# A change to a kernel

A Trainium2 kernel in raw Bass. Each change is traced through the code before it is run; then its result is given, and at the end why.

## The reference

~~~python
import numpy as np
import jax
import jax.numpy as jnp
def _softmax(x, axis=-1):
    return jax.nn.softmax(x, axis=axis)
def _gelu(x):
    return jax.nn.gelu(x, approximate=True)
def _silu(x):
    return jax.nn.silu(x)
def _sigmoid(x):
    return jax.nn.sigmoid(x)
def _layernorm(x, axis=-1, eps=1e-05):
    m = jnp.mean(x, axis=axis, keepdims=True)
    v = jnp.var(x, axis=axis, keepdims=True)
    return (x - m) / jnp.sqrt(v + eps)
def _scatter_add(tgt, idx, src, axis=0):
    return tgt.at[idx].add(src)
def _segment_sum(src, seg, n):
    return jax.ops.segment_sum(src, seg, n)
kernel_name = 'mk_rec_standalone_d1_rec_r8_12985b'
def setup_inputs(seed: int=0):
    np.random.seed(seed)
    _w = jnp.asarray
    def _rec_inputs():
        import jax
        import jax.numpy as jnp
        _rk = jax.random.key(seed)
        r_ids = jax.random.randint(jax.random.fold_in(_rk, 1), (512, 32, 20), 0, 12500, jnp.int32)
        r_lengths = jax.random.randint(jax.random.fold_in(_rk, 2), (512, 32), 0, 21, jnp.int32)
        return (r_ids, r_lengths)
    r_ids, r_lengths = _rec_inputs()
    def _L0_rec_setup():
        import jax, jax.numpy as jnp
        import numpy as np
        B, F, V, L, E = (512, 32, 12500, 20, 64)
        key = jax.random.key(seed)
        k1, k2, k3 = jax.random.split(key, 3)
        ids = jax.random.randint(k1, (B, F, L), 0, V, dtype=jnp.int64)
        lengths = jax.random.randint(k2, (B, F), 0, L + 1, dtype=jnp.int64)
        tables = jax.random.normal(k3, (F, V, E), dtype=jnp.float32) * 0.02
        return {'ids': ids, 'lengths': lengths, 'tables': tables}
    _L0_rec_all = _L0_rec_setup()
    _L0_rec_in = {k: v for k, v in _L0_rec_all.items() if k in ('tables',)}
    del _L0_rec_all
    return {'r_ids': r_ids, 'r_lengths': r_lengths, 'L0_rec_tables': _L0_rec_in['tables']}
def reference(r_ids, r_lengths, L0_rec_tables):
    import jax
    import jax.numpy as jnp
    def _L0_rec_ref(ids, lengths, tables):
        import jax, jax.numpy as jnp
        import numpy as np
        B, F, V, L, E = (512, 32, 12500, 20, 64)
        F_, V_, E_ = tables.shape
        Bq, _, L_ = ids.shape
        flat = tables.reshape(F_ * V_, E_)
        offs = jnp.arange(F_, dtype=ids.dtype)[None, :, None] * V_
        emb = flat[ids + offs]
        mask = (jnp.arange(L_) < lengths[..., None]).astype(emb.dtype)
        pooled = jnp.einsum('bfle,bfl->bfe', emb, mask)
        out = pooled.reshape(Bq, F_ * E_)
        return jnp.nan_to_num(out)
    y = _L0_rec_ref(r_ids, r_lengths, L0_rec_tables)
    return y
_drawn_inputs = setup_inputs
def setup_inputs(seed=0):
    import zlib
    import numpy as np
    out = dict(_drawn_inputs(seed))
    spreads = {}
    factors = {}
    for name, (base, spread) in spreads.items():
        noise = np.random.default_rng([zlib.crc32(name.encode()), seed]).standard_normal(out[name].shape)
        drawn = base * np.exp(spread * noise) if base else spread * noise
        out[name] = jnp.asarray(drawn.astype(out[name].dtype))
    for name, factor in factors.items():
        out[name] = (out[name] * factor).astype(out[name].dtype)
    return out
~~~

## The kernel

This version passes the check below.

~~~python
from contextlib import ExitStack
import concourse.bass as bass
from concourse import mybir
P = 128
SLOTS = 4
SKIP = 1 << 22
FMAX = 3.4028234663852886e38
ALU = mybir.AluOpType
F32 = mybir.dt.float32
I32 = mybir.dt.int32
AX_X = mybir.AxisListType.X
def build_embedding_bag(nc, ids, lengths, tables, out):
    B, F, L = ids.shape
    _, V, E = tables.shape
    BLOCKS = B // P
    TILES = BLOCKS * F
    STEPS = TILES // SLOTS
    assert B % P == 0 and F % SLOTS == 0 and F * V + SKIP < 1 << 24
    table_rows = tables.rearrange("f v e -> (f v) e")
    ids_rows = ids.rearrange("(k p) f l -> p k (f l)", p=P)
    length_rows = lengths.rearrange("(k p) f -> p k f", p=P)
    out_rows = out.rearrange("(k p) n -> k p n", p=P)
    with ExitStack() as ctx:
        def sb(name, shape, dt):
            return ctx.enter_context(nc.sbuf_tensor(name, shape, dt))
        def sem(name):
            return ctx.enter_context(nc.semaphore(name))
        id_tile = sb("id_tile", [P, BLOCKS, F * L], I32)
        len_tile = sb("len_tile", [P, BLOCKS, F], I32)
        first_row = sb("first_row", [P, F, L], I32)
        position = sb("position", [P, F, L], I32)
        masked = sb("masked", [P, F, L], I32)
        row_of = sb("row_of", [P, TILES, L], I32)
        row_now = sb("row_now", [P, SLOTS, L], I32)
        rows = sb("rows", [P, SLOTS, L * E], F32)
        pooled = sb("pooled", [P, BLOCKS, F * E], F32)
        clamped = sb("clamped", [P, F * E], F32)
        is_number = sb("is_number", [P, F * E], I32)
        result = sb("result", [P, BLOCKS, F * E], F32)
        ids_in = sem("ids_in")
        lengths_in = sem("lengths_in")
        iotas_done = sem("iotas_done")
        index_step = sem("index_step")
        buffer_ready = [sem(f"buffer_ready{s}") for s in range(SLOTS)]
        rows_in = [sem(f"rows_in{s}") for s in range(SLOTS)]
        fill_begun = sem("fill_begun")
        pooled_done = sem("pooled_done")
        clean_step = sem("clean_step")
        block_done = sem("block_done")
        stored = sem("stored")
        block = ctx.enter_context(nc.Block())
        @block.sync
        def _(sp):
            sp.dma_start(id_tile[:], ids_rows).then_inc(ids_in, 16)
            sp.dma_start(len_tile[:], length_rows).then_inc(lengths_in, 16)
            for k in range(BLOCKS):
                sp.wait_ge(block_done, k + 1)
                sp.dma_start(out_rows[k], result[:, k, :]).then_inc(stored, 16)
            sp.wait_ge(stored, 16 * BLOCKS)
        @block.gpsimd
        def _(pool):
            nc.gpsimd.iota(first_row[:], pattern=[[V, F], [0, L]], base=0, channel_multiplier=0).then_inc(iotas_done, 1)
            nc.gpsimd.iota(position[:], pattern=[[0, F], [1, L]], base=0, channel_multiplier=0).then_inc(iotas_done, 1)
            last_row = pool.to_reg(F * V - 1)
            with pool.Fori(0, STEPS) as step:
                for s in range(SLOTS):
                    pool.wait_ge(buffer_ready[s], step + 1)
                    pool.sem_inc(fill_begun, 1)
                    for l in range(L):
                        nc.gpsimd.indirect_dma_start(
                            out=rows[:, s, l * E:(l + 1) * E], out_offset=None, in_=table_rows,
                            in_offset=bass.IndirectOffsetOnAxis(ap=row_now[:, s, l:l + 1], axis=0),
                            bounds_check=last_row, oob_is_err=False).then_inc(rows_in[s], 16)
        @block.vector
        def _(dve):
            dve.wait_ge(iotas_done, 2)
            dve.wait_ge(ids_in, 16)
            dve.wait_ge(lengths_in, 16)
            n = 0
            for k in range(BLOCKS):
                idx = row_of[:, k * F:(k + 1) * F, :]
                lens = len_tile[:, k, :].unsqueeze(2).to_broadcast([P, F, L])
                nc.vector.tensor_tensor(masked[:], position[:], lens, ALU.is_ge).then_inc(index_step, 1)
                nc.vector.tensor_tensor(idx, id_tile[:, k, :].rearrange("p (f l) -> p f l", l=L), first_row[:],
                                        ALU.add).then_inc(index_step, 1)
                n += 2
                dve.wait_ge(index_step, n)
                nc.vector.scalar_tensor_tensor(out=idx, in0=masked[:], scalar=float(SKIP), in1=idx,
                                               op0=ALU.mult, op1=ALU.add).then_inc(index_step, 1)
                n += 1
                dve.wait_ge(index_step, n)
            for s in range(SLOTS):
                nc.vector.memset(rows[:, s, :], 0.0).then_inc(index_step, 1)
                n += 1
                dve.wait_ge(index_step, n)
                nc.vector.tensor_copy(row_now[:, s, :], row_of[:, s, :]).then_inc(buffer_ready[s], 1)
            def pool_tile(step, s):
                t = step * SLOTS + s
                dve.wait_ge(rows_in[s], (step + 1) * 16 * L)
                nc.vector.tensor_reduce(
                    out=pooled[:].rearrange("p k (f e) -> p (k f) e", e=E)[:, bass.ds(t, 1), :].rearrange("p a e -> p (a e)"),
                    in_=rows[:, s, :].rearrange("p (l e) -> p e l", e=E), axis=AX_X, op=ALU.add).then_inc(pooled_done, 1)
                dve.wait_ge(pooled_done, t + 1)
            with dve.Fori(0, STEPS - 1) as step:
                for s in range(SLOTS):
                    pool_tile(step, s)
                    nc.vector.memset(rows[:, s, :], 0.0).then_inc(index_step, 1)
                    dve.wait_ge(index_step, step * SLOTS + (n + s + 1))
                    nc.vector.tensor_copy(row_now[:, s, :],
                                          row_of[:, bass.ds((step + 1) * SLOTS + s, 1), :].rearrange("p a l -> p (a l)")
                                          ).then_inc(buffer_ready[s], 1)
            for s in range(SLOTS):
                pool_tile(STEPS - 1, s)
            c = 0
            for k in range(BLOCKS):
                nc.vector.memset(result[:, k, :], 0.0).then_inc(clean_step, 1)
                nc.vector.tensor_scalar(clamped[:], pooled[:, k, :], FMAX, -FMAX, ALU.min, ALU.max).then_inc(clean_step, 1)
                nc.vector.tensor_tensor(is_number[:], pooled[:, k, :], pooled[:, k, :], ALU.is_equal).then_inc(clean_step, 1)
                c += 3
                dve.wait_ge(clean_step, c)
                nc.vector.copy_predicated(result[:, k, :], is_number[:], clamped[:]).then_inc(block_done, 1)
                dve.wait_ge(block_done, k + 1)
_INS = ["r_ids", "r_lengths", "L0_rec_tables"]
def kernel(**inputs):
    import numpy as _np
    import concourse.bacc as _bacc
    from concourse import mybir as _mybir
    from concourse.bass_utils import run_bass_kernel_spmd as _run
    nc = _bacc.Bacc("TRN2", target_bir_lowering=False, num_devices=1)
    arrays, args = {}, []
    for name in _INS:
        a = _np.ascontiguousarray(inputs[name])
        arrays[f"in_{name}_dram"] = a
        args.append(nc.dram_tensor(f"in_{name}_dram", a.shape, _mybir.dt.from_np(a.dtype), kind="ExternalInput").ap())
    B, F, _ = inputs["r_ids"].shape
    E = inputs["L0_rec_tables"].shape[2]
    out = nc.dram_tensor("out_0_dram", (B, F * E), _mybir.dt.float32, kind="ExternalOutput").ap()
    build_embedding_bag(nc, *args, out)
    r = _run(nc, [arrays], core_ids=[0])
    return r.results[0]["out_0_dram"]
~~~

## The check

Each version is built for the chip and then run in the instruction-level simulator with its race detector on. The run must end, and the outputs must be finite and agree with the reference within bounds. A version can fail by a data race, a semaphore race, a deadlock, NaN or inf, wrong values, a read of memory that it has not written, or a refusal by the build. The simulator fills memory that was never written with NaN and refuses most reads of bytes that still belong to an earlier tile.

## Change 1, to the kernel above

~~~diff
--- before.py
+++ after.py
@@ -2,139 +2,447 @@
 import concourse.bass as bass
 from concourse import mybir
 P = 128
-SLOTS = 4
+M = 20
+ROUNDS = 4
+TRIO = 3
+GROUP = 2 * TRIO
+SETS = 3
+CHUNKS = 7
+PER_CHUNK = 6
+SLOTS = 3
+CLEAN = 256
+LAG = 2
 SKIP = 1 << 22
 FMAX = 3.4028234663852886e38
+MAGIC = 12582912.0
 ALU = mybir.AluOpType
+ACT = mybir.ActivationFunctionType
 F32 = mybir.dt.float32
+F16 = mybir.dt.float16
+BF16 = mybir.dt.bfloat16
 I32 = mybir.dt.int32
 AX_X = mybir.AxisListType.X
-def build_embedding_bag(nc, ids, lengths, tables, out):
+def geometry(B, V):
+    J = -(-V // P)
+    HALF = B // 2
+    return J, HALF, 1 + CHUNKS * PER_CHUNK
+def build_embedding_bag(nc, ids, lengths, tables, lookup_ids, lookup_lengths, lookup_place, ramps, fold, out):
     B, F, L = ids.shape
     _, V, E = tables.shape
+    J, HALF, GROUPS = geometry(B, V)
+    G = F - M
     BLOCKS = B // P
-    TILES = BLOCKS * F
-    STEPS = TILES // SLOTS
-    assert B % P == 0 and F % SLOTS == 0 and F * V + SKIP < 1 << 24
+    FPR = M // ROUNDS
+    PHASES = 2 * FPR
+    WIDE = J * TRIO
+    JC = J // CHUNKS
+    CE = JC * E
+    PADDED = GROUPS * GROUP
+    PIECES = G * E // CLEAN
+    assert BLOCKS == ROUNDS and M % ROUNDS == 0 and J % CHUNKS == 0 and JC % 2 == 0 and G % SLOTS == 0
+    assert HALF + 2 * E <= 512 and PADDED >= HALF and TRIO * L <= 64 and WIDE <= 512 and HALF <= 256 and 2 * E == P
+    assert (M - 1) * V + J * P <= F * V and F * V + SKIP < 1 << 24
     table_rows = tables.rearrange("f v e -> (f v) e")
-    ids_rows = ids.rearrange("(k p) f l -> p k (f l)", p=P)
-    length_rows = lengths.rearrange("(k p) f -> p k f", p=P)
     out_rows = out.rearrange("(k p) n -> k p n", p=P)
+    half_rows = out.rearrange("(h k p) n -> h p k n", h=2, p=P)
     with ExitStack() as ctx:
         def sb(name, shape, dt):
             return ctx.enter_context(nc.sbuf_tensor(name, shape, dt))
+        def psum(name, shape, dt):
+            return ctx.enter_context(nc.psum_tensor(name, shape, dt))
         def sem(name):
             return ctx.enter_context(nc.semaphore(name))
-        id_tile = sb("id_tile", [P, BLOCKS, F * L], I32)
-        len_tile = sb("len_tile", [P, BLOCKS, F], I32)
-        first_row = sb("first_row", [P, F, L], I32)
-        position = sb("position", [P, F, L], I32)
-        masked = sb("masked", [P, F, L], I32)
-        row_of = sb("row_of", [P, TILES, L], I32)
+        counts = [sb(f"counts{h}", [P, J, PADDED], BF16) for h in range(2)]
+        table = sb("table", [P, 2, J * E], F32)
+        low = sb("low", [P, J * E], BF16)
+        onehot_p = sb("onehot_p", [P, SETS, P], BF16)
+        onehot_j = sb("onehot_j", [P, SETS, WIDE], BF16)
+        ramp = sb("ramp", [P, P + WIDE], F16)
+        place = sb("place", [P, 2], F32)
+        p_of = sb("p_of", [P, M * 2 * GROUPS], F32)
+        j_of = sb("j_of", [P, M * 2 * GROUPS], F32)
+        folder = sb("folder", [P, E], F32)
+        sums_sb = sb("sums_sb", [P, 2, HALF], F32)
+        clean = sb("clean", [P, 2, 2 * E], F32)
+        row_of = sb("row_of", [P, BLOCKS * G + SLOTS, L], I32)
         row_now = sb("row_now", [P, SLOTS, L], I32)
         rows = sb("rows", [P, SLOTS, L * E], F32)
-        pooled = sb("pooled", [P, BLOCKS, F * E], F32)
-        clamped = sb("clamped", [P, F * E], F32)
-        is_number = sb("is_number", [P, F * E], I32)
-        result = sb("result", [P, BLOCKS, F * E], F32)
-        ids_in = sem("ids_in")
-        lengths_in = sem("lengths_in")
+        gathered = sb("gathered", [P, G * E], F32)
+        gathered_clean = sb("gathered_clean", [P, G * E], F32)
+        zero = sb("zero", [P, CLEAN], F32)
+        is_nan = sb("is_nan", [P, CLEAN], I32)
+        N = M * 2 * GROUPS
+        scratch = counts[1][:].rearrange("p a b -> p (a b)").bitcast(I32)
+        at = [0]
+        def piece(n, dt=I32):
+            at[0] += n
+            v = scratch[:, at[0] - n:at[0]]
+            return v if dt == I32 else v.bitcast(dt)
+        look_id, look_len = piece(N), piece(N)
+        work_a, work_b = piece(N, F32), piece(N, F32)
+        id_tile = piece(BLOCKS * G * L).rearrange("p (k n) -> p k n", k=BLOCKS)
+        len_tile = piece(BLOCKS * G).rearrange("p (k n) -> p k n", k=BLOCKS)
+        first_row = piece(G * L).rearrange("p (f l) -> p f l", l=L)
+        position = piece(G * L).rearrange("p (f l) -> p f l", l=L)
+        masked = piece(G * L).rearrange("p (f l) -> p f l", l=L)
+        pairs = [psum(f"pairs{s}", [P, 2, 512], F32) for s in range(SETS)]
+        bank = [psum(f"bank{h}", [P, 512], F32) for h in range(2)]
+        sums = [b[:, 0:HALF] for b in bank]
+        folded = [b[:, HALF:HALF + 2 * E] for b in bank]
+        inputs_in = sem("inputs_in")
+        lookups_in = sem("lookups_in")
+        gather_in = sem("gather_in")
         iotas_done = sem("iotas_done")
-        index_step = sem("index_step")
+        table_in = [sem(f"table_in{c}") for c in range(CHUNKS)]
+        table_landed = sem("table_landed")
+        onehots_ready = [sem(f"onehots_ready{s}") for s in range(SETS)]
+        counted = [sem(f"counted{s}") for s in range(SETS)]
+        set_free = [sem(f"set_free{s}") for s in range(SETS)]
+        rest_done = sem("rest_done")
+        parts_ready = sem("parts_ready")
+        table_used = sem("table_used")
+        sums_done = sem("sums_done")
+        sums_saved = sem("sums_saved")
+        folded_done = sem("folded_done")
+        folded_read = sem("folded_read")
+        cleaned = sem("cleaned")
+        stored = [sem(f"stored{h}") for h in range(2)]
+        vec = sem("vec")
+        clean_step = sem("clean_step")
+        clean_checked = sem("clean_checked")
+        buffer_zeroed = sem("buffer_zeroed")
         buffer_ready = [sem(f"buffer_ready{s}") for s in range(SLOTS)]
+        fill_begun = sem("fill_begun")
         rows_in = [sem(f"rows_in{s}") for s in range(SLOTS)]
-        fill_begun = sem("fill_begun")
-        pooled_done = sem("pooled_done")
-        clean_step = sem("clean_step")
-        block_done = sem("block_done")
-        stored = sem("stored")
+        added = sem("added")
+        gathered_ready = sem("gathered_ready")
+        gathered_stored = sem("gathered_stored")
+        def set_of(ph, g):
+            return (ph + g) % SETS
+        def uses(rnd, ph, c, i, s):
+            per_round = sum(set_of(a, g) == s for a in range(PHASES) for g in range(GROUPS))
+            before = sum(set_of(a, g) == s for a in range(ph) for g in range(GROUPS))
+            inside = sum(set_of(ph, g) == s for g in range(1 + i))
+            return rnd * per_round + c * (PER_CHUNK // SETS) + (before + inside)
         block = ctx.enter_context(nc.Block())
         @block.sync
         def _(sp):
-            sp.dma_start(id_tile[:], ids_rows).then_inc(ids_in, 16)
-            sp.dma_start(len_tile[:], length_rows).then_inc(lengths_in, 16)
-            for k in range(BLOCKS):
-                sp.wait_ge(block_done, k + 1)
-                sp.dma_start(out_rows[k], result[:, k, :]).then_inc(stored, 16)
-            sp.wait_ge(stored, 16 * BLOCKS)
+            sp.dma_start(look_id, lookup_ids).then_inc(lookups_in, 16)
+            sp.dma_start(look_len, lookup_lengths).then_inc(lookups_in, 16)
+            sp.dma_start(ramp[:], ramps).then_inc(inputs_in, 16)
+            sp.dma_start(place[:], lookup_place).then_inc(inputs_in, 16)
+            sp.dma_start(folder[:], fold).then_inc(inputs_in, 16)
+            def load(f, c, wait=True):
+                if wait and c == CHUNKS - 1:
+                    sp.wait_ge(sums_done, 2 * f)
+                elif wait:
+                    sp.wait_ge(table_used, (f - 1) * (CHUNKS - 1) + (c + 1))
+                src = table_rows[bass.ds(f * V, J * P), :].rearrange("(p j) e -> p (j e)", j=J)
+                sp.dma_start(table[:, 0, c * CE:(c + 1) * CE], src[:, c * CE:(c + 1) * CE]).then_inc(table_in[c], 16)
+            def report(f, c):
+                sp.wait_ge(table_in[c], f * 16 + 16)
+                sp.sem_inc(table_landed, 1)
+            def store(f, h):
+                sp.wait_ge(cleaned, 2 * f + (h + 1))
+                dst = half_rows[h][:, :, bass.ds(f * E, E)]
+                sp.dma_start(dst, clean[:, h, :].rearrange("p (k e) -> p k e", e=E)).then_inc(stored[h], 16)
+            for c in range(CHUNKS):
+                load(0, c, wait=False)
+            for c in range(CHUNKS):
+                report(0, c)
+            with sp.Fori(1, M) as f:
+                for c in range(CHUNKS):
+                    load(f, c)
+                    if c:
+                        report(f, c - 1)
+                report(f, CHUNKS - 1)
+                store(f - 1, 0)
+                store(f - 1, 1)
+            store(M - 1, 0)
+            store(M - 1, 1)
+            for h in range(2):
+                sp.wait_ge(stored[h], 16 * M)
         @block.gpsimd
         def _(pool):
-            nc.gpsimd.iota(first_row[:], pattern=[[V, F], [0, L]], base=0, channel_multiplier=0).then_inc(iotas_done, 1)
-            nc.gpsimd.iota(position[:], pattern=[[0, F], [1, L]], base=0, channel_multiplier=0).then_inc(iotas_done, 1)
+            nc.gpsimd.iota(first_row, pattern=[[V, G], [0, L]], base=M * V, channel_multiplier=0).then_inc(iotas_done, 1)
+            nc.gpsimd.iota(position, pattern=[[0, G], [1, L]], base=0, channel_multiplier=0).then_inc(iotas_done, 1)
             last_row = pool.to_reg(F * V - 1)
-            with pool.Fori(0, STEPS) as step:
-                for s in range(SLOTS):
-                    pool.wait_ge(buffer_ready[s], step + 1)
+            with pool.Fori(0, ROUNDS) as rnd:
+                for t in range(G):
+                    s = t % SLOTS
+                    pool.wait_ge(buffer_ready[s], rnd * (G // SLOTS) + (t // SLOTS + 1))
                     pool.sem_inc(fill_begun, 1)
                     for l in range(L):
                         nc.gpsimd.indirect_dma_start(
                             out=rows[:, s, l * E:(l + 1) * E], out_offset=None, in_=table_rows,
                             in_offset=bass.IndirectOffsetOnAxis(ap=row_now[:, s, l:l + 1], axis=0),
                             bounds_check=last_row, oob_is_err=False).then_inc(rows_in[s], 16)
+        @block.scalar
+        def _(act):
+            ids_rows = ids[:, M:F, :].rearrange("(k p) f l -> p k (f l)", p=P)
+            len_rows = lengths[:, M:F].rearrange("(k p) f -> p k f", p=P)
+            act.dma_start(id_tile, ids_rows).then_inc(gather_in, 16)
+            act.dma_start(len_tile, len_rows).then_inc(gather_in, 16)
+            def save_counts(rnd, ph, c, i):
+                s = set_of(ph, i + 1)
+                g = PER_CHUNK * c + (i + 1)
+                act.wait_ge(counted[s], uses(rnd, ph, c, i, s) + 1)
+                dst = counts[ph % 2][:, :, bass.ds(g * GROUP, GROUP)].rearrange("p j (t b) -> p t j b", t=2)
+                src = pairs[s][:, :, 0:WIDE].rearrange("p t (j b) -> p t j b", b=TRIO)
+                nc.scalar.activation(dst, src, ACT.Copy).then_inc(set_free[s], 1)
+            def save_sums(q, h):
+                act.wait_ge(sums_done, q + 1)
+                nc.scalar.activation(sums_sb[:, h, :], sums[h], ACT.Copy).then_inc(sums_saved, 1)
+            def store_gathered(rnd):
+                act.wait_ge(gathered_ready, rnd * PIECES + PIECES)
+                dst = out_rows[bass.ds(rnd, 1), :, M * E:F * E].rearrange("a p n -> (a p) n")
+                act.dma_start(dst, gathered_clean[:]).then_inc(gathered_stored, 16)
+            def round_(rnd, first):
+                for ph in range(PHASES):
+                    q = rnd * PHASES + ph
+                    save_counts(rnd, ph, 0, -1)
+                    if ph == 1 and not first:
+                        store_gathered(rnd - 1)
+                    with act.Fori(0, CHUNKS) as c:
+                        for i in range(PER_CHUNK - 1):
+                            save_counts(rnd, ph, c, i)
+                    if not (first and ph == 0):
+                        save_sums(q - 1, (ph - 1) % 2)
+            round_(0, True)
+            with act.Fori(1, ROUNDS) as rnd:
+                round_(rnd, False)
+            save_sums(2 * M - 1, 1)
+            store_gathered(ROUNDS - 1)
+            act.wait_ge(gathered_stored, 16 * ROUNDS)
+        @block.tensor
+        def _(pe):
+            pe.wait_ge(inputs_in, 48)
+            def count(rnd, ph, c, i):
+                s = set_of(ph, i + 1)
+                n = uses(rnd, ph, c, i, s)
+                pe.wait_ge(onehots_ready[s], n + 1)
+                if not (isinstance(n, int) and n == 0):
+                    pe.wait_ge(set_free[s], n)
+                for t in range(2):
+                    last = nc.tensor.matmul(pairs[s][:, t, 0:WIDE], onehot_p[64 * t:64 * t + 64, s, :],
+                                            onehot_j[64 * t:64 * t + 64, s, :], start=True, stop=True)
+                last.then_inc(counted[s], 1)
+            parts = table[:].bitcast(BF16).rearrange("p t (j e x) -> p t j e x", e=E, x=2)
+            def multiply(h, j0, j1, used):
+                for j in range(j0, j1):
+                    for x, part in enumerate((parts[:, 0, j, :, 1], parts[:, 1, j, :, 1],
+                                              low[:, j * E:(j + 1) * E])):
+                        n = 3 * j + x
+                        r = 64 * (n % 2)
+                        last = nc.tensor.matmul(bank[h][r:r + E, 0:HALF], part, counts[h][:, j, 0:HALF],
+                                                start=(n < 2), stop=(n >= 3 * J - 2))
+                if j1 == J:
+                    last.then_inc(sums_done, 1)
+                elif used:
+                    last.then_inc(table_used, 1)
+            def fold_sums(q, h):
+                pe.wait_ge(sums_saved, q + 1)
+                for k in range(HALF // P):
+                    last = nc.tensor.matmul(folded[h][:, k * E:(k + 1) * E], sums_sb[:, h, k * P:(k + 1) * P],
+                                            folder[:], start=True, stop=True)
+                last.then_inc(folded_done, 1)
+            def phase(rnd, ph, with_counts=True, with_products=True, with_fold=True):
+                q = rnd * PHASES + ph
+                h = (ph - 1) % 2
+                if with_counts:
+                    count(rnd, ph, 0, -1)
+                if with_products:
+                    for s in range(SETS):
+                        pe.wait_ge(set_free[s], uses(rnd, ph, 0, -2, s))
+                    if not (isinstance(q, int) and q < 3):
+                        pe.wait_ge(folded_read, q - 2)
+                for c in range(CHUNKS):
+                    for i in range(PER_CHUNK):
+                        if with_counts:
+                            count(rnd, ph, c, i)
+                        if with_products and i % 3 == 2:
+                            if h == 0 and i == 2:
+                                pe.wait_ge(parts_ready, rnd * (FPR * CHUNKS) + ((ph - 1) // 2 * CHUNKS + c + 1))
+                            half = JC // 2
+                            j0 = c * JC + (i // 3) * half
+                            multiply(h, j0, j0 + half, used=(h == 1 and i == 5))
+                    if c == 0 and with_fold:
+                        fold_sums(q - 2, ph % 2)
+            for ph in range(PHASES):
+                phase(0, ph, with_products=ph >= 1, with_fold=ph >= 2)
+            with pe.Fori(1, ROUNDS) as rnd:
+                for ph in range(PHASES):
+                    phase(rnd, ph)
+            phase(ROUNDS, 0, with_counts=False)
+            fold_sums(2 * M - 1, 1)
         @block.vector
         def _(dve):
+            n = [0]
+            def step(ins):
+                n[0] += 1
+                ins.then_inc(vec, 1)
+                dve.wait_ge(vec, n[0])
+            nc.vector.memset(zero[:], 0.0)
+            nc.vector.memset(row_of[:, BLOCKS * G:, :], 0)
+            for s in range(SLOTS):
+                nc.vector.memset(rows[:, s, :], 0.0)
             dve.wait_ge(iotas_done, 2)
-            dve.wait_ge(ids_in, 16)
-            dve.wait_ge(lengths_in, 16)
-            n = 0
+            dve.wait_ge(gather_in, 32)
             for k in range(BLOCKS):
-                idx = row_of[:, k * F:(k + 1) * F, :]
-                lens = len_tile[:, k, :].unsqueeze(2).to_broadcast([P, F, L])
-                nc.vector.tensor_tensor(masked[:], position[:], lens, ALU.is_ge).then_inc(index_step, 1)
-                nc.vector.tensor_tensor(idx, id_tile[:, k, :].rearrange("p (f l) -> p f l", l=L), first_row[:],
-                                        ALU.add).then_inc(index_step, 1)
-                n += 2
-                dve.wait_ge(index_step, n)
-                nc.vector.scalar_tensor_tensor(out=idx, in0=masked[:], scalar=float(SKIP), in1=idx,
-                                               op0=ALU.mult, op1=ALU.add).then_inc(index_step, 1)
-                n += 1
-                dve.wait_ge(index_step, n)
-            for s in range(SLOTS):
-                nc.vector.memset(rows[:, s, :], 0.0).then_inc(index_step, 1)
-                n += 1
-                dve.wait_ge(index_step, n)
-                nc.vector.tensor_copy(row_now[:, s, :], row_of[:, s, :]).then_inc(buffer_ready[s], 1)
-            def pool_tile(step, s):
-                t = step * SLOTS + s
-                dve.wait_ge(rows_in[s], (step + 1) * 16 * L)
-                nc.vector.tensor_reduce(
-                    out=pooled[:].rearrange("p k (f e) -> p (k f) e", e=E)[:, bass.ds(t, 1), :].rearrange("p a e -> p (a e)"),
-                    in_=rows[:, s, :].rearrange("p (l e) -> p e l", e=E), axis=AX_X, op=ALU.add).then_inc(pooled_done, 1)
-                dve.wait_ge(pooled_done, t + 1)
-            with dve.Fori(0, STEPS - 1) as step:
-                for s in range(SLOTS):
-                    pool_tile(step, s)
-                    nc.vector.memset(rows[:, s, :], 0.0).then_inc(index_step, 1)
-                    dve.wait_ge(index_step, step * SLOTS + (n + s + 1))
-                    nc.vector.tensor_copy(row_now[:, s, :],
-                                          row_of[:, bass.ds((step + 1) * SLOTS + s, 1), :].rearrange("p a l -> p (a l)")
-                                          ).then_inc(buffer_ready[s], 1)
-            for s in range(SLOTS):
-                pool_tile(STEPS - 1, s)
-            c = 0
-            for k in range(BLOCKS):
-                nc.vector.memset(result[:, k, :], 0.0).then_inc(clean_step, 1)
-                nc.vector.tensor_scalar(clamped[:], pooled[:, k, :], FMAX, -FMAX, ALU.min, ALU.max).then_inc(clean_step, 1)
-                nc.vector.tensor_tensor(is_number[:], pooled[:, k, :], pooled[:, k, :], ALU.is_equal).then_inc(clean_step, 1)
-                c += 3
-                dve.wait_ge(clean_step, c)
-                nc.vector.copy_predicated(result[:, k, :], is_number[:], clamped[:]).then_inc(block_done, 1)
-                dve.wait_ge(block_done, k + 1)
-_INS = ["r_ids", "r_lengths", "L0_rec_tables"]
-def kernel(**inputs):
-    import numpy as _np
-    import concourse.bacc as _bacc
-    from concourse import mybir as _mybir
-    from concourse.bass_utils import run_bass_kernel_spmd as _run
-    nc = _bacc.Bacc("TRN2", target_bir_lowering=False, num_devices=1)
-    arrays, args = {}, []
-    for name in _INS:
-        a = _np.ascontiguousarray(inputs[name])
-        arrays[f"in_{name}_dram"] = a
-        args.append(nc.dram_tensor(f"in_{name}_dram", a.shape, _mybir.dt.from_np(a.dtype), kind="ExternalInput").ap())
-    B, F, _ = inputs["r_ids"].shape
-    E = inputs["L0_rec_tables"].shape[2]
-    out = nc.dram_tensor("out_0_dram", (B, F * E), _mybir.dt.float32, kind="ExternalOutput").ap()
+                idx = row_of[:, k * G:(k + 1) * G, :]
+                lens = len_tile[:, k, :].unsqueeze(2).to_broadcast([P, G, L])
+                nc.vector.tensor_tensor(masked, position, lens, ALU.is_ge)
+                step(nc.vector.tensor_tensor(idx, id_tile[:, k, :].rearrange("p (f l) -> p f l", l=L), first_row, ALU.add))
+                step(nc.vector.scalar_tensor_tensor(out=idx, in0=masked, scalar=float(SKIP), in1=idx,
+                                                    op0=ALU.mult, op1=ALU.add))
+                if k == 0:
+                    for s in range(SLOTS):
+                        nc.vector.tensor_copy(row_now[:, s, :], row_of[:, s, :]).then_inc(buffer_ready[s], 1)
+            dve.wait_ge(inputs_in, 48)
+            dve.wait_ge(lookups_in, 32)
+            step(nc.vector.tensor_scalar(work_a, look_id, 1.0 / J, 0.5 / J - 0.5, ALU.mult, ALU.add))
+            step(nc.vector.tensor_scalar(p_of[:], work_a, MAGIC, MAGIC, ALU.add, ALU.subtract))
+            step(nc.vector.scalar_tensor_tensor(out=work_b, in0=p_of[:], scalar=-float(J), in1=look_id,
+                                                op0=ALU.mult, op1=ALU.add))
+            step(nc.vector.tensor_scalar(work_a, work_b, float(TRIO), place[:, 1:2], ALU.mult, ALU.add))
+            step(nc.vector.scalar_tensor_tensor(out=j_of[:], in0=look_len, scalar=place[:, 0:1], in1=work_a,
+                                                op0=ALU.is_gt, op1=ALU.mult))
+            def onehots(rnd, ph, c, i):
+                s = set_of(ph, i + 1)
+                k = uses(rnd, ph, c, i, s)
+                if not (isinstance(k, int) and k == 0):
+                    dve.wait_ge(counted[s], k)
+                col = rnd * (PHASES * GROUPS) + c * PER_CHUNK + (ph * GROUPS + i + 1)
+                nc.vector.tensor_scalar(onehot_p[:, s, :], ramp[:, 0:P], p_of[:, bass.ds(col, 1)], None, ALU.is_equal)
+                nc.vector.tensor_scalar(onehot_j[:, s, :], ramp[:, P:], j_of[:, bass.ds(col, 1)], None,
+                                        ALU.is_equal).then_inc(onehots_ready[s], 1)
+            def save_counts(rnd, ph, c, i):
+                s = set_of(ph, i + 1)
+                g = PER_CHUNK * c + (i + 1)
+                dve.wait_ge(counted[s], uses(rnd, ph, c, i, s) + 1)
+                dst = counts[ph % 2][:, :, bass.ds(g * GROUP, GROUP)].rearrange("p j (t b) -> p t j b", t=2)
+                src = pairs[s][:, :, 0:WIDE].rearrange("p t (j b) -> p t j b", b=TRIO)
+                nc.vector.tensor_copy(dst, src).then_inc(set_free[s], 1)
+            high_of_table = table[:, 0, :].bitcast(BF16).rearrange("p (n x) -> p n x", x=2)[:, :, 1]
+            high_of_rest = table[:, 1, :].bitcast(BF16).rearrange("p (n x) -> p n x", x=2)[:, :, 1]
+            def cut_rest(f, c):
+                sl = bass.ds(c * CE, CE)
+                dve.wait_ge(table_landed, f * CHUNKS + c + 1)
+                nc.vector.tensor_tensor(table[:, 1, sl], table[:, 0, sl], high_of_table[:, sl],
+                                        ALU.subtract).then_inc(rest_done, 1)
+            def cut_low(f, c):
+                sl = bass.ds(c * CE, CE)
+                dve.wait_ge(rest_done, f * CHUNKS + c + 1)
+                nc.vector.tensor_tensor(low[:, sl], table[:, 1, sl], high_of_rest[:, sl],
+                                        ALU.subtract).then_inc(parts_ready, 1)
+            def cleaning(dst, src, k):
+                w = dst.shape[1]
+                nc.vector.tensor_tensor(is_nan[:, 0:w], src, src, ALU.not_equal).then_inc(clean_step, 1)
+                nc.vector.tensor_scalar(dst, src, FMAX, -FMAX, ALU.min, ALU.max).then_inc(clean_step, 1)
+                dve.wait_ge(clean_step, k * 2 + 2)
+                dve.sem_inc(clean_checked, 1)
+                return nc.vector.copy_predicated(dst, is_nan[:, 0:w], zero[:, 0:w])
+            def clean_half(rnd, ph):
+                q = rnd * PHASES + (ph - 2)
+                h = ph % 2
+                if not (isinstance(q, int) and q == 0):
+                    dve.wait_ge(cleaned, q)
+                dve.wait_ge(folded_done, q + 1)
+                f = rnd * FPR + (ph // 2 - 1)
+                if not (isinstance(f, int) and f == 0):
+                    dve.wait_ge(stored[h], f * 16)
+                nc.vector.tensor_copy(clean[:, h, :], folded[h]).then_inc(folded_read, 1)
+                dve.wait_ge(folded_read, q + 1)
+                cleaning(clean[:, h, :], clean[:, h, :], q + rnd * PIECES).then_inc(cleaned, 1)
+            def clean_gathered(rnd):
+                if not (isinstance(rnd, int) and rnd == 0):
+                    dve.wait_ge(gathered_stored, rnd * 16)
+                dve.wait_ge(cleaned, rnd * PHASES + (PHASES - 2))
+                for m in range(PIECES):
+                    sl = slice(m * CLEAN, (m + 1) * CLEAN)
+                    if m:
+                        dve.wait_ge(gathered_ready, rnd * PIECES + m)
+                    cleaning(gathered_clean[:, sl], gathered[:, sl],
+                             rnd * (PHASES + PIECES) + (PHASES - 2 + m)).then_inc(gathered_ready, 1)
+            def add_rows(rnd, t):
+                s = t % SLOTS
+                k = rnd * G + t
+                if t == 0 and not (isinstance(rnd, int) and rnd == 0):
+                    dve.wait_ge(gathered_ready, rnd * PIECES)
+                dve.wait_ge(rows_in[s], rnd * (G // SLOTS * 16 * L) + (t // SLOTS + 1) * 16 * L)
+                nc.vector.tensor_reduce(out=gathered[:, t * E:(t + 1) * E],
+                                        in_=rows[:, s, :].rearrange("p (l e) -> p e l", e=E),
+                                        axis=AX_X, op=ALU.add).then_inc(added, 1)
+                dve.wait_ge(added, k + 1)
+                nc.vector.memset(rows[:, s, :], 0.0).then_inc(buffer_zeroed, 1)
+                dve.wait_ge(buffer_zeroed, k + 1)
+                nc.vector.tensor_copy(row_now[:, s, :], row_of[:, bass.ds(k + SLOTS, 1), :].rearrange("p a l -> p (a l)")
+                                      ).then_inc(buffer_ready[s], 1)
+            def chunk(rnd, ph, c, cut):
+                f = rnd * FPR + ph // 2
+                for i in range(PER_CHUNK):
+                    onehots(rnd, ph, c, i)
+                    if cut is not None and i == 0:
+                        cut_rest(f, c + cut)
+                    if cut is not None and i == 3:
+                        cut_low(f, c + cut)
+                save_counts(rnd, ph, c, PER_CHUNK - 1)
+            def round_(rnd, first):
+                t = 0
+                for ph in range(PHASES):
+                    onehots(rnd, ph, 0, -1)
+                    for lo, hi in ((0, LAG), (LAG, CHUNKS)):
+                        cut = {(0, LAG): -LAG, (1, 0): CHUNKS - LAG}.get((ph % 2, lo))
+                        if first and ph == 0 and lo == 0:
+                            for c in range(lo, hi):
+                                chunk(rnd, ph, c, cut)
+                        else:
+                            with dve.Fori(lo, hi) as c:
+                                chunk(rnd, ph, c, cut)
+                        while t < G and t * 2 * PHASES // G <= 2 * ph + (lo > 0):
+                            add_rows(rnd, t)
+                            t += 1
+                        if lo == 0 and not (first and ph < 2):
+                            clean_half(rnd, ph)
+                clean_gathered(rnd)
+            round_(0, True)
+            with dve.Fori(1, ROUNDS) as rnd:
+                round_(rnd, False)
+            clean_half(ROUNDS, 0)
+            clean_half(ROUNDS, 1)
+def kernel(r_ids, r_lengths, L0_rec_tables):
+    import numpy as np
+    import concourse.bacc as bacc
+    from concourse.bass_utils import run_bass_kernel_spmd
+    ids, lengths, tables = (np.ascontiguousarray(a) for a in (r_ids, r_lengths, L0_rec_tables))
+    B, F, L = ids.shape
+    _, V, E = tables.shape
+    J, HALF, GROUPS = geometry(B, V)
+    def by_group(a):
+        padded = np.zeros((2, GROUPS * GROUP, M, L), a.dtype)
+        padded[:, :HALF] = a.reshape(2, HALF, M, L)
+        there = np.zeros((2, 64, M, 2, GROUPS), a.dtype)
+        there[:, :TRIO * L] = padded.reshape(2, GROUPS, 2, TRIO, M, L).transpose(2, 3, 5, 4, 0, 1).reshape(
+            2, TRIO * L, M, 2, GROUPS)
+        return there.reshape(P, M * 2 * GROUPS)
+    place = np.zeros((2, 64, 2), np.float32)
+    place[:, :, 0] = 1 << 20
+    place[:, :TRIO * L, 0] = np.arange(TRIO * L) % L
+    place[:, :TRIO * L, 1] = 1 + np.arange(TRIO * L) // L
+    ramps = np.concatenate([np.arange(P), 1 + np.arange(J * TRIO)]).astype(np.float16)
+    arrays = {
+        "ids": ids,
+        "lengths": lengths,
+        "tables": tables,
+        "lookup_ids": by_group(ids[:, :M]),
+        "lookup_lengths": by_group(np.broadcast_to(lengths[:, :M, None], (B, M, L))),
+        "lookup_place": place.reshape(P, 2),
+        "ramps": np.tile(ramps, (P, 1)),
+        "fold": np.tile(np.eye(E, dtype=np.float32), (2, 1)),
+    }
+    nc = bacc.Bacc("TRN2", target_bir_lowering=False, num_devices=1)
+    args = [nc.dram_tensor(n, a.shape, mybir.dt.from_np(a.dtype), kind="ExternalInput").ap()
+            for n, a in arrays.items()]
+    out = nc.dram_tensor("out", (B, F * E), F32, kind="ExternalOutput").ap()
     build_embedding_bag(nc, *args, out)
-    r = _run(nc, [arrays], core_ids=[0])
-    return r.results[0]["out_0_dram"]
+    return run_bass_kernel_spmd(nc, [arrays], core_ids=[0]).results[0]["out"]
~~~

### Trace

1. Hunks in order.
- Constants and `geometry`: J=98, HALF=256, GROUPS=43, G=12, WIDE=294, JC=14, CE=896, PADDED=258, PIECES=3, PHASES=10.
- SBUF: two `counts`, `table`, `low`, one-hots, `rows` and cleaning buffers, with setup pieces aliased onto `counts[1]`.
- PSUM: `pairs` and `bank`.
- Semaphores: `set_free`, `counted`, `onehots_ready`, `table_*` and the cleaning set.
- sync: loads `table`, reports, stores `clean`. gpsimd: gathers 12 features into 3 slots.
- scalar: saves counts and sums. tensor: counts, multiplies, folds. vector: indices, one-hots, three-way split, pooling, cleaning.
- `kernel`: host regrouping of ids.

2. Space. SBUF bytes per partition: counts 101136, table 50176, low 12544, one-hots 768+1764, ramp 844, place 8, p_of and j_of 13760, folder 256, sums_sb 2048, clean 1024, row_of 4080, row_now 240, rows 15360, gathered pair 6144, zero and is_nan 2048. The total is 212200. Rounding each to 32 bytes adds about 150. The Trainium skill gives about 208 KiB usable, so it fits by roughly 500 bytes. PSUM is 3*2+2 = 8 banks, exactly full.

3. Does the alias on `counts[1]` hold? The pieces take 4*1720+960+48+720 = 8608 of 12642 words. `counts[1]` is first written in phase 1, after `counted`, which needs `onehots_ready`, which follows every setup `step` on the vector queue. The iotas and loads were awaited earlier. Closed.

4. Index mathematics. (id+0.5)/98-0.5, rounded by MAGIC, is floor(id/98), at most 127. `j_of` is 3j+1+b, or 0 when masked, and the ramp begins at 1, so a zero matches nothing. Rows 60..63 get the threshold 1<<20, hence 0. The host order (t,b,l,f,h,g) gives column f*86+h*43+g, and `col` is rnd*430+ph*43+6c+i+1, which agrees. The count destination g*6+t*3+b is the bag within the half. Feature 19 reads rows 237500..250043, inside the table.

5. Can `uses` miscount? Before group 6c+i+1 each set has 2c uses from whole chunks plus those among groups 0..i. One phase gives 14 per set plus one for set ph%3; a round gives 144, 143, 143. At the round edge, group 42 of phase 9 and group 0 of phase 0 both take set 0. The vector engine saves group 42 before making the next one-hot, so no cycle arises.

6. Can `set_free[s]`, incremented by scalar and vector, be met by the wrong increment? `count` for use n has `pe.wait_ge(set_free[s], n)` before the matmul. Increment n+1 needs `counted` n+1, which needs that wait. The increments form a chain. The waits before products take `uses(..., -2, s)`, all earlier uses, so the previous phase's counts are all saved.

7. Counts reuse: phase q+1 overwrites the buffer read by the products of phase q. Its first `counted` comes from a matmul after those products, and the skill's TensorE page says matmuls complete in program order. Closed.

8. PSUM. The two count matmuls use row tiles 0 and 64 but different banks of `pairs`. Products go to partitions 0:64 and 64:128 of one bank, as column tiles. `start=(n < 2)` clears two quadrants each, matching the PSUM page's rule of bank times written quadrants, so neither clears the other. The bank then runs sums_done, scalar save, fold, vector read, `folded_read`, next product. At q=3 the wait is 1, meaning fold 0 was read; at q=40 it is 38, fold 37. Fold in phase q uses bank q%2, products use the other. No collision.

9. Table pipeline. For f=1, chunk 0 loads when `table_used` is 1 and chunk 6 when `sums_done` is 2; both come from phase 2, the last reader of feature 0. Six `table_used` per feature match (f-1)*6. `report(f,0)` stands behind `load(f,1)`, so it needs PE chunk 1 of phase 2; vector asks for it at chunk 2, after supplying chunk 1. Middle: chunk 6 asks for report 4, behind load 5, needing PE chunk 5. Report 5 needs the end of phase 2 and is asked for in phase 3. PE first asks for chunk 5 parts in phase 3 at c=5; they are made at vector chunk 0. No cycle.

10. Cleaning and stores. In phase q vector waits for `folded_done` q-1, given by PE after chunk 0 while vector has supplied chunks 0 and 1. `clean_step` call number is q+3rnd for halves and 13rnd+8+m for gathered pieces; finally 38+12=50 and 51, all equal to the earlier call counts. `stored[0]` at the last is 19*16=304, reached by the store of feature 18. Gathered storing in scalar phase 1 follows vector's end of the previous round.

11. Is `is_nan` overwritten early after the last gathered piece? `clean_half(4, 0)` first waits for its own later copy through `folded_read`, which completes after the predicated copy on that in-order queue. In earlier rounds the t=0 `add_rows` waits on `gathered_ready`. Closed.

12. In-place `cleaning(clean, clean)`: the comparison reads `clean` and the `tensor_scalar` overwrites it with no wait between. The skill calls the Vector queue strict FIFO, and its stated stale case is read-after-write, not write-after-read; the later reader waits on both increments. The comparison likely consumes each element before the following instruction writes it. Some exposure to the race detector remains.

13. Gather. `row_of` has 51 tiles and the last copy reads tile 50, which was zeroed. Slot waits go to 4*rnd+4, and rows_in ends at 16*320=5120. All 12 tiles are pooled per round, since for t=11 the value 18 is at most 19. Masked ids exceed `last_row` and leave zeros.

14. Values. high, high-of-rest and rounded low cover the fp32 mantissa; counts up to 20 are exact in BF16. The fold adds partitions e and 64+e in fp32. Every read column of counts, sums and clean is written first.

15. Weighing. No certain fault was found. The riskiest new accesses are the shared `set_free` chain, closed by `pe.wait_ge(set_free[s], n)`, and the unwaited in-place clamp, which rests on queue order. The forecast is a pass, with residual risk in race detection and the narrow SBUF margin.

Verdict before the run: it passes the check (chance of passing: 80 in 100).

### Result

The version passed the check.

## Why change 1 passed

A near version failed with a data race:

~~~text
PsumBankConflict: PSUM bank conflict (core 0): Activation READ(sums) and the earlier PE WRITE(sums) both use PSUM bank 6, partitions 0-31, and nothing orders them: the earlier instruction is PE instruction #15003 and engine Activation is only synchronized with PE instructions through #14982.
Prior Instruction I-11953 :  PE Matmult out=[dt.float32@sums_set+256:[[512, 64], [1, 256]]] in=[dt.bfloat16@counts1_set+1548:[[25284, 128], [1, 256]], dt.bfloat16@low_set+384:[[6272, 128], [1, 64]]] start_tensor_calc=False stop_tensor_calc=False tile_size=(128, 64) tile_position=(0, 0) 
[cut]
~~~

From that version to this one (the hunks that bear on the fault; 2 others are left out):

~~~diff
--- before.py
+++ after.py
@@ -87,6 +87,7 @@
         masked = piece(G * L).rearrange("p (f l) -> p f l", l=L)
         pairs = [psum(f"pairs{s}", [P, 2, 512], F32) for s in range(SETS)]
-        sums = psum("sums", [P, 2, 256], F32)
-        folded = psum("folded", [P, 2, 256], F32)
+        bank = [psum(f"bank{h}", [P, 512], F32) for h in range(2)]
+        sums = [b[:, 0:HALF] for b in bank]
+        folded = [b[:, HALF:HALF + 2 * E] for b in bank]
         inputs_in = sem("inputs_in")
         lookups_in = sem("lookups_in")
@@ -192,5 +193,5 @@
             def save_sums(q, h):
                 act.wait_ge(sums_done, q + 1)
-                nc.scalar.activation(sums_sb[:, h, :], sums[:, h, 0:HALF], ACT.Copy).then_inc(sums_saved, 1)
+                nc.scalar.activation(sums_sb[:, h, :], sums[h], ACT.Copy).then_inc(sums_saved, 1)
             def store_gathered(rnd):
                 act.wait_ge(gathered_ready, rnd * PIECES + PIECES)
@@ -234,5 +235,5 @@
                         n = 3 * j + x
                         r = 64 * (n % 2)
-                        last = nc.tensor.matmul(sums[r:r + E, h, 0:HALF], part, counts[h][:, j, 0:HALF],
+                        last = nc.tensor.matmul(bank[h][r:r + E, 0:HALF], part, counts[h][:, j, 0:HALF],
                                                 start=(n < 2), stop=(n >= 3 * J - 2))
                 if j1 == J:
@@ -242,8 +243,6 @@
             def fold_sums(q, h):
                 pe.wait_ge(sums_saved, q + 1)
-                if not (isinstance(q, int) and q < 2):
-                    pe.wait_ge(cleaned, q - 1)
                 for k in range(HALF // P):
-                    last = nc.tensor.matmul(folded[:, h, k * E:(k + 1) * E], sums_sb[:, h, k * P:(k + 1) * P],
+                    last = nc.tensor.matmul(folded[h][:, k * E:(k + 1) * E], sums_sb[:, h, k * P:(k + 1) * P],
                                             folder[:], start=True, stop=True)
                 last.then_inc(folded_done, 1)
@@ -257,5 +256,5 @@
                         pe.wait_ge(set_free[s], uses(rnd, ph, 0, -2, s))
                     if not (isinstance(q, int) and q < 3):
-                        pe.wait_ge(sums_saved, q - 2)
+                        pe.wait_ge(folded_read, q - 2)
                 for c in range(CHUNKS):
                     for i in range(PER_CHUNK):
~~~

Two accumulations alternate, and the easiest break is the Activation engine reading one half's sums while PE already accumulates the other half.

In the near version, `sums = psum("sums", [P, 2, 256], F32)` is 2*256*4 = 2048 bytes, so both halves fill one bank. Its guard `pe.wait_ge(sums_saved, q - 2)` orders only reuse of the same half. The message shows this: PE writes `sums_set+256` (half 1) in bank 6, and the Activation READ of `sums` in that bank is synchronized only through PE #14982, before #15003. The read was likely of half 0.

Here `bank = [psum(f"bank{h}", [P, 512], F32) for h in range(2)]` gives each half its own bank. `sums[h]` and `folded[h]` share it, and the chain `sums_done`, `sums_saved`, `folded_done`, `folded_read` serializes their accesses. In phase q the products are number q-1 and `pe.wait_ge(folded_read, q - 2)` demands that fold q-3, the previous user of that bank, has been read. This also covers the removed wait on `cleaned`: the next fold into a bank follows those products in PE order.

The deciding rule is the Trainium skill's PSUM page, agreeing with the message: order different engines by bank and quadrant, even at disjoint columns.

On a chip. No chip run of this version is shown, and a pass in the simulator leaves that open.

The trace in hindsight. The forecast was right. Step 8 decided it: it put fold and products of a phase in opposite banks and ran the chain to `folded_read`, with 1 at q=3 and 38 at q=40, both correct on recount. The SBUF total of 212200 bytes, the 8608 alias words and the last cleaning calls 50 and 51 also recount. The pass settles, for build and simulator, the narrow SBUF margin of step 2 and the unwaited in-place clamp of step 12. Step 15 named other accesses as riskiest, though step 8 had closed the one the near version got wrong.

To carry over. When a change alternates PSUM accumulators between PE and a reading engine, work out which bank each half occupies and check that every cross-engine pair in that bank is ordered, not only the accesses to the same half.
